# A change to a kernel

A Trainium2 kernel in raw Bass. Each change is traced through the code before it is run; then its result is given, and at the end why.

## The reference

~~~python
import numpy as np
import jax
import jax.numpy as jnp
def _softmax(x, axis=-1):
    return jax.nn.softmax(x, axis=axis)
def _gelu(x):
    return jax.nn.gelu(x, approximate=True)
def _silu(x):
    return jax.nn.silu(x)
def _sigmoid(x):
    return jax.nn.sigmoid(x)
def _layernorm(x, axis=-1, eps=1e-05):
    m = jnp.mean(x, axis=axis, keepdims=True)
    v = jnp.var(x, axis=axis, keepdims=True)
    return (x - m) / jnp.sqrt(v + eps)
def _scatter_add(tgt, idx, src, axis=0):
    return tgt.at[idx].add(src)
def _segment_sum(src, seg, n):
    return jax.ops.segment_sum(src, seg, n)
kernel_name = 'mk_adj_preln_d1_adj_r2_1e0d8c'
def setup_inputs(seed: int=0):
    np.random.seed(seed)
    _w = jnp.asarray
    def _rec_inputs():
        import jax
        import jax.numpy as jnp
        _gk = jax.random.key(seed)
        x = -0.0005207 + 1.001 * jax.random.normal(jax.random.fold_in(_gk, 1), (3327, 256), jnp.float32)
        _a = jax.random.bernoulli(jax.random.fold_in(_gk, 2), 0.00961827, (3327, 3327))
        _a = jnp.logical_or(_a, jnp.eye(3327, dtype=bool))
        _af = _a.astype(jnp.float32)
        _af = _af * jax.random.uniform(jax.random.fold_in(_gk, 3), (3327, 3327), jnp.float32, 0.05, 1)
        adj = _af
        return (x, adj)
    x, adj = _rec_inputs()
    def _L0_gnn_setup():
        import jax, jax.numpy as jnp
        import numpy as np
        N, D_IN, D_ATTN, STEPS, P_NUC, TAU = (2048, 256, 64, 2, 0.9, 1.0)
        LN_EPS = 1e-05
        def _xavier(key, shape):
            fan_in, fan_out = (shape[-2], shape[-1])
            lim = np.sqrt(6.0 / (fan_in + fan_out))
            return jax.random.uniform(key, shape, jnp.float32, -lim, lim)
        def _adj_from_feats(Xa, W1, W2, W3):
            Q = Xa @ W1
            K = Xa @ W3
            logits = Q @ W2 @ K.T / TAU
            idx = jnp.argsort(-logits, axis=1)
            vals = jnp.take_along_axis(logits, idx, axis=1)
            csum = jnp.cumsum(jax.nn.softmax(vals, axis=1), axis=1)
            k_i = jnp.sum(csum < P_NUC, axis=1) + 1
            ranks = jnp.arange(logits.shape[1])[None, :]
            keep_sorted = ranks < k_i[:, None]
            inv = jnp.argsort(idx, axis=1)
            keep = jnp.take_along_axis(keep_sorted, inv, axis=1)
            masked = jnp.where(keep, logits, -jnp.inf)
            return jax.nn.softmax(masked, axis=1)
        key = jax.random.key(seed)
        ks = jax.random.split(key, 9)
        return {'X': jax.random.normal(ks[0], (N, D_IN), jnp.float32), 'S': jax.random.uniform(ks[1], (N, N), jnp.float32), 'W1': _xavier(ks[2], (D_IN, D_ATTN)), 'W2': _xavier(ks[3], (D_ATTN, D_ATTN)), 'W3': _xavier(ks[4], (D_IN, D_ATTN)), 'U1': _xavier(ks[5], (STEPS, D_IN, D_IN)), 'U2': _xavier(ks[6], (STEPS, D_IN, D_IN)), 'U3': _xavier(ks[7], (STEPS, D_IN, D_IN)), 'gamma': jnp.ones((D_IN,), jnp.float32), 'beta': jnp.zeros((D_IN,), jnp.float32)}
    _L0_gnn_all = _L0_gnn_setup()
    _L0_gnn_in = {k: v for k, v in _L0_gnn_all.items() if k in ('W1', 'W2', 'W3', 'U1', 'U2', 'U3', 'gamma', 'beta')}
    del _L0_gnn_all
    return {'x': x, 'adj': adj, 'L0_gnn_W1': _L0_gnn_in['W1'], 'L0_gnn_W2': _L0_gnn_in['W2'], 'L0_gnn_W3': _L0_gnn_in['W3'], 'L0_gnn_U1': _L0_gnn_in['U1'], 'L0_gnn_U2': _L0_gnn_in['U2'], 'L0_gnn_U3': _L0_gnn_in['U3'], 'L0_gnn_gamma': _L0_gnn_in['gamma'], 'L0_gnn_beta': _L0_gnn_in['beta']}
def reference(x, adj, L0_gnn_W1, L0_gnn_W2, L0_gnn_W3, L0_gnn_U1, L0_gnn_U2, L0_gnn_U3, L0_gnn_gamma, L0_gnn_beta):
    import jax
    import jax.numpy as jnp
    def _L0_gnn_ref(X, S, W1, W2, W3, U1, U2, U3, gamma, beta):
        import jax, jax.numpy as jnp
        import numpy as np
        N, D_IN, D_ATTN, STEPS, P_NUC, TAU = (2048, 256, 64, 2, 0.9, 1.0)
        LN_EPS = 1e-05
        def _xavier(key, shape):
            fan_in, fan_out = (shape[-2], shape[-1])
            lim = np.sqrt(6.0 / (fan_in + fan_out))
            return jax.random.uniform(key, shape, jnp.float32, -lim, lim)
        def _adj_from_feats(Xa, W1, W2, W3):
            Q = Xa @ W1
            K = Xa @ W3
            logits = Q @ W2 @ K.T / TAU
            idx = jnp.argsort(-logits, axis=1)
            vals = jnp.take_along_axis(logits, idx, axis=1)
            csum = jnp.cumsum(jax.nn.softmax(vals, axis=1), axis=1)
            k_i = jnp.sum(csum < P_NUC, axis=1) + 1
            ranks = jnp.arange(logits.shape[1])[None, :]
            keep_sorted = ranks < k_i[:, None]
            inv = jnp.argsort(idx, axis=1)
            keep = jnp.take_along_axis(keep_sorted, inv, axis=1)
            masked = jnp.where(keep, logits, -jnp.inf)
            return jax.nn.softmax(masked, axis=1)
        n = X.shape[0]
        S = S + jnp.eye(n, dtype=X.dtype)
        Rf = S / jnp.clip(S.sum(axis=1, keepdims=True), 1e-12)
        Rb = S / jnp.clip(S.sum(axis=0), 1e-12)[:, None]
        Xf, Xb, Xa = (X, X, X)
        Z = jnp.zeros_like(X)
        for s in range(STEPS):
            A = _adj_from_feats(Xa, W1, W2, W3)
            Xf = Rf @ Xf
            Xb = Rb @ Xb
            Xa = A @ Xa
            Z = Z + (Xf @ U1[s] + Xb @ U2[s] + Xa @ U3[s])
        Y = X + Z
        mu = Y.mean(axis=-1, keepdims=True)
        var = Y.var(axis=-1, keepdims=True)
        return (Y - mu) / jnp.sqrt(var + LN_EPS) * gamma + beta
    h = jnp.maximum(_layernorm(x, axis=-1), 0.0)
    x = x + _L0_gnn_ref(h, adj, L0_gnn_W1, L0_gnn_W2, L0_gnn_W3, L0_gnn_U1, L0_gnn_U2, L0_gnn_U3, L0_gnn_gamma, L0_gnn_beta)
    return x
_drawn_inputs = setup_inputs
def setup_inputs(seed=0):
    import zlib
    import numpy as np
    out = dict(_drawn_inputs(seed))
    spreads = {'L0_gnn_gamma': (1.0, 0.2), 'L0_gnn_beta': (0.0, 0.1)}
    factors = {}
    for name, (base, spread) in spreads.items():
        noise = np.random.default_rng([zlib.crc32(name.encode()), seed]).standard_normal(out[name].shape)
        drawn = base * np.exp(spread * noise) if base else spread * noise
        out[name] = jnp.asarray(drawn.astype(out[name].dtype))
    for name, factor in factors.items():
        out[name] = (out[name] * factor).astype(out[name].dtype)
    return out
~~~

## The kernel

This version passes the check below. Parts that the changes do not touch are left out, as marked.

~~~python
from contextlib import ExitStack
import numpy as np
import concourse.bass as bass
from concourse import mybir
F32 = mybir.dt.float32
F32R = mybir.dt.float32r
BF16 = mybir.dt.bfloat16
I32 = mybir.dt.int32
ALU = mybir.AluOpType
ACT = mybir.ActivationFunctionType
AX_X = mybir.AxisListType.X
P = 128
N = 3327
NT = (N + P - 1) // P
NP = NT * P
D = 256
DH = D // P
DA = 64
TILES = 2
GROUPS = NT // TILES
HALF = NT // 2
CHUNK = 512
CHUNKS = [(c, min(CHUNK, NP - c)) for c in range(0, NP, CHUNK)]
NC = len(CHUNKS)
BLOCKS = CHUNK // P
PASSES = (NT + BLOCKS - 1) // BLOCKS
ROW = 2 * D + 2
LN_EPS = 1e-5
P_NUC = 0.9
SAMPLE = NP // 8
# ... lines 31 to 37 stand in the diff
ROUND = 1.5 * 2.0 ** 23
def gnn_program(nc, x, adjt, w1, w2d, w3d, u1, u2, u3, gamma, beta, ident_in, out):
    q_hi = nc.dram_tensor("q_hi", (NT, P, P), F32, kind="Internal").ap()
    q_lo = nc.dram_tensor("q_lo", (NT, P, P), F32, kind="Internal").ap()
    x3 = x.rearrange("(t p) d -> t p d", p=P)
    xa_dram = nc.dram_tensor("xa_dram", (NT, P, D), F32, kind="Internal").ap()
    part_dram = nc.dram_tensor("part_dram", (NT, P, 2 * D), F32, kind="Internal").ap()
    with ExitStack() as ctx:
        def sb(name, shape, dt=F32):
            return ctx.enter_context(nc.sbuf_tensor(name, shape, dt))
        def sem(name):
            return ctx.enter_context(nc.semaphore(name))
        feat = sb("feat", [P, NT, ROW])
        xa = sb("xa", [P, NT, D])
        colacc = xa[:, :, 0:P]
        kt = sb("kt", [P, NP], F32R)
        e = [[sb(f"e{s}{a}", [P, NP]) for a in range(TILES)] for s in range(2)]
        w = sb("w", [P, NP])
# ... lines 56 to 59 left out
        junk = sb("junk", [P, SAMPLE], BF16)
# ... lines 61 to 73 left out
        w2s = sb("w2s", [DA, P])
        w3s = sb("w3s", [P, DH, P])
        ident = sb("ident", [P, P])
        gb = sb("gb", [P, 2, D])
        rowsum = sb("rowsum", [P, NT])
        rrow = sb("rrow", [P, NT])
        rcol = sb("rcol", [P, NT])
        ratio = sb("ratio", [P, NT])
        bn = w[:, 0:6 * NT].rearrange("p (t k) -> p t k", k=6)
        ybn = sb("ybn", [P, TILES, 6])
        yvar = sb("yvar", [P, TILES, 2])
        ystd = sb("ystd", [P, TILES])
        yrstd = sb("yrstd", [P, TILES])
        cols = sb("cols", [P, TILES, 3])
        spare = w[:, 6 * CHUNK:]
        var = spare[:, 0:2 * NT].rearrange("p (t k) -> p t k", k=2)
        rstd = spare[:, 2 * NT:3 * NT]
# ... lines 91 to 105 stand in the diff
        c3 = sb("c3", [P, TILES, 12])
        pen = sb("pen", [P, TILES, 8])
        vg = sb("vg", [P, TILES, 8])
        unres = sb("unres", [P, 1])
        flag = sb("flag", [P, 32], I32)
        flagt = sb("flagt", [P, 32], I32)
        flagr = sb("flagr", [1, P], I32)
        flagm = sb("flagm", [1, 1], I32)
        def bank(name):
            return ctx.enter_context(nc.psum_tensor(name, [P, CHUNK], F32))
        lg = [bank("lg0"), bank("lg1")]
        tr = [bank("tr0"), bank("tr1")]
        sg = [bank("sg0"), bank("sg1")]
        ax = bank("ax")
        op = bank("op")
        loaded = sem("loaded")
        const_ready = sem("const_ready")
# ... lines 123 to 165 left out
        def per_tile(step, g, a=0):
# ... lines 167 to 200 left out
        def _(sp):
# ... lines 202 to 208 left out
            for step in range(2):
# ... lines 210 to 220 left out
                for i, (c, n) in enumerate(PREP):
# ... lines 222 to 228 left out
                def slot(g, par, end, solve, begin, step=step):
# ... lines 230 to 265 left out
        def _(pe):
            pe.wait_ge(loaded, 7 * 16)
            for step in range(2):
# ... lines 269 to 273 left out
                for i, (c, n) in enumerate(PREP):
                    for d in range(DH):
# ... lines 276 to 278 left out
                        for b in range(n // P):
                            last = pe.transpose(tr[d][:, b * P:(b + 1) * P],
                                                src[:, c // P + b, d * P:(d + 1) * P], ident[:, :])
                        last.then_inc(prep_tr, 1)
# ... lines 283 to 286 left out
                    for d in range(DH):
                        last = pe.matmul(ax[0:DA, 0:n], w1s[:, d, :], pt[d][:, 0:n], start=d == 0, stop=d == DH - 1)
                    last.then_inc(prep_q, 1)
                    for d in range(DH):
                        last = pe.matmul(sg[0][:, 0:n], w3s[:, d, :], pt[d][:, 0:n], start=d == 0, stop=d == DH - 1)
# ... lines 292 to 296 left out
                def slot(g, par, end, solve, begin, step=step):
                    def transposes(n, pairs):
                        i, sources = pairs
                        wait(pe, tr_copied, n - 1)
                        for b, s in enumerate(sources):
                            last = pe.transpose(tr[i][:, b * P:(b + 1) * P], s, ident[:, :])
                        last.then_inc(tr_done, 1)
                    if end:
                        es = e[1 - par]
                        base = entries_before(step, g - 1)
                        for a in range(TILES):
                            pe.wait_ge(kept_ready, per_tile(step, g - 1, a) + 1)
                            for k in range(PASSES + 1):
                                if k < PASSES:
                                    i = (a * PASSES + k) % 2
                                    blocks = range(k * BLOCKS, min(NT, (k + 1) * BLOCKS))
                                    transposes(base + a * PASSES + k, (i, [es[a][:, j * P:(j + 1) * P] for j in blocks]))
                                if k >= 1:
# ... lines 315 to 318 left out
                                    for b, j in enumerate(range((k - 1) * BLOCKS, min(NT, k * BLOCKS))):
                                        values = xa[:, j, :] if step else h_tile(j)
                                        last = pe.matmul(ax[:, a * D:(a + 1) * D], pt[i][:, b * P:(b + 1) * P], values,
                                                         start=j == 0, stop=j == NT - 1)
                                    last.then_inc(pt_used, 1)
                    if begin:
                        for a in range(TILES):
                            pe.wait_ge(q_loaded[a], 32 * (GROUPS * step + g + 2))
                            for k, (c, n) in enumerate(CHUNKS):
# ... lines 328 to 331 left out
                    if begin:
                        width = 2 * D if step else D + 1
                        for a in range(TILES):
                            wait(pe, gr_ready, per_tile(step, g + 1, a) - TILES + 1)
                            for half in range(2):
                                pe.wait_ge(slab_loaded[half], 16 * (per_tile(step, g + 1, a) + 1))
                                for b in range(HALF):
# ... lines 339 to 344 left out
                                    last = pe.matmul(dst, slab[half][:, b, :], rhs, start=j == 0, stop=j == NT - 1)
                                last.then_inc(slab_used, 1)
                    if end:
# ... lines 348 to 353 left out
                        for a in range(TILES):
                            grs = gr[1 - par][a]
# ... lines 356 to 362 left out
                            for k, s in enumerate(srcs):
# ... lines 364 to 366 left out
                            for k in range(banks):
# ... lines 368 to 370 left out
                                if step == 0:
# ... lines 372 to 374 left out
                                    for d in range(DH):
                                        last = pe.matmul(op[:, 0:D], pt[i][:, (2 + d) * P:(3 + d) * P], u3s[:, d, :],
                                                         start=False, stop=d == DH - 1, skip_group_check=True)
                                elif k == 0:
                                    for d in range(2 * DH):
                                        wgt = u12[:, d % DH, D:2 * D] if d < DH else u12[:, d % DH, 0:D]
                                        last = pe.matmul(op[:, 0:D], pt[i][:, d * P:(d + 1) * P], wgt, start=d == 0, stop=False)
                                else:
                                    for d in range(DH):
                                        last = pe.matmul(op[:, 0:D], pt[i][:, d * P:(d + 1) * P], u3s[:, d, :],
                                                         start=False, stop=d == DH - 1)
                                last.then_inc(pt_used, 1)
                slots(slot, pe)
        @block.scalar
        def _(act):
# ... lines 390 to 396 left out
            for step in range(2):
                for i, (c, n) in enumerate(PREP):
# ... lines 399 to 421 left out
                def slot(g, par, end, solve, begin, step=step):
# ... lines 423 to 426 left out
                    if end:
                        base = entries_before(step, g - 1)
                        for a in range(TILES):
# ... lines 430 to 434 left out
                            act.activation(xs[a][:, :], ax[:, a * D:(a + 1) * D], ACT.Copy,
                                           scale=rden[1 - par][:, a:a + 1]).then_inc(xs_ready, 1)
                    if begin:
                        es = e[1 - par]
                        for a in range(TILES):
                            if end:
                                act.wait_ge(pt_used, ax_done(step, g - 1, a))
                            for k, (c, n) in enumerate(CHUNKS):
                                i = (a * NC + k) % 2
                                m = min(n, N - c)
                                act.wait_ge(lg_done, NC * per_tile(step, g + 1, a) + k + 1)
                                act.activation(es[a][:, c:c + m], lg[i][:, 0:m], ACT.Copy).then_inc(lg_copied, 1)
                        for a in range(TILES):
                            act.wait_ge(max_ready, per_tile(step, g + 1, a) + 1)
                            act.activation(halfmax[1 - par][:, a:a + 1], negmax[1 - par][:, a:a + 1], ACT.Copy,
                                           scale=0.5).then_inc(half_ready, 1)
                            act.wait_ge(half_ready, 3 * per_tile(step, g + 1, a) + 1)
                            act.activation(junk[:, :], es[a][:, 0:SAMPLE], ACT.Exp, bias=halfmax[1 - par][:, a:a + 1],
                                           scale=0.5, accum_out=Zh[1 - par][:, a:a + 1]).then_inc(half_ready, 2)
                            act.wait_ge(half_ready, 3 * per_tile(step, g + 1, a) + 3)
                            act.activation(es[a][:, 0:N], es[a][:, 0:N], ACT.Exp, bias=negmax[1 - par][:, a:a + 1],
                                           accum_out=Z[1 - par][:, a:a + 1]).then_inc(e_ready, 1)
# ... lines 457 to 476 left out
        def _(pool):
            pool.memset(epsc[:, :], LN_EPS).then_inc(const_ready, 1)
            for s in range(2):
                for a in range(TILES):
                    pool.memset(e[s][a][:, N:NP], 0.0).then_inc(const_ready, 1)
            pool.memset(flag[:, :], 0).then_inc(const_ready, 1)
            for c in (v8, c1, c2, c3):
# ... lines 484 to 488 left out
            for step in range(2):
                def slot(g, par, end, solve, begin, step=step):
                    if solve and step == 0:
                        for a in range(TILES):
                            t = TILES * g + a
                            pool.wait_ge(gr_ready, per_tile(0, g, a) + 1)
                            pool.tensor_copy(feat[:, bass.ds(t, 1), D + 1:2 * D + 1],
                                             gr[par][a][:, 0:D].rearrange("p (t d) -> p t d", t=1)).then_inc(gr_copied, 1)
                    if begin and step == 0:
                        for a in range(TILES):
                            for half in range(2):
# ... lines 500 to 502 left out
                                pool.tensor_tensor(acc, acc, slab[half][:, :, :], ALU.add).then_inc(slab_summed, 1)
                    if end and step == 1:
                        for a in range(TILES):
# ... lines 506 to 510 left out
                            pool.tensor_tensor(y[a], y[a], gb[:, 1, :], ALU.add).then_inc(pool_chain, 1)
                            pool.wait_ge(pool_chain, n + 2)
                            pool.tensor_tensor(y[a], y[a], xres[a], ALU.add).then_inc(y_done, 1)
                slots(slot, pool)
        @block.vector
        def _(dve):
# ... lines 517 to 525 left out
            dve.reciprocal(rstd[:, :], rstd[:, :])
            dve.drain()
            dve.scalar_tensor_tensor(nmr[:, :], var[:, :, 0], -1.0, rstd[:, :], ALU.mult, ALU.mult).then_inc(std_ready, 1)
            more = dve.alloc_register("more")
            for step in range(2):
                if step:
                    dve.wait_ge(slab_summed, 2 * NT)
                    dve.tensor_reduce(colsum[:, :], colacc, AX_X, ALU.add)
                    dve.drain()
                    dve.tensor_scalar(colsum[:, :], colsum[:, :], 1.0, 1e-12, ALU.add, ALU.max)
                    dve.drain()
                    dve.reciprocal(rcol[:, :], colsum[:, :])
                    dve.drain()
                    dve.tensor_tensor(ratio[:, :], rowsum[:, :], rcol[:, :], ALU.mult)
                    dve.drain().then_inc(ratio_ready, 1)
                for i, (c, n) in enumerate(PREP):
                    dve.wait_ge(prep_hi, NC * step + i + 1)
                    dve.tensor_tensor(kt[DA:P, c:c + n], sg[0][DA:P, 0:n], k_hs[DA:P, 0:n].bitcast(F32), ALU.subtract)
                    dve.tensor_tensor(q_ls[:, i % 2, 0:n], sg[1][:, 0:n], q_hs[:, i % 2, 0:n].bitcast(F32), ALU.subtract)
                    dve.drain().then_inc(prep_lo, 1)
# ... lines 546 to 552 stand in the diff
                            dve.drain()
                    def graph():
                        for a in range(TILES):
                            t = bass.ds(TILES * g + a, 1)
                            dve.wait_ge(slab_used, sg_done(step, g, a))
                            if step == 0:
                                if not isinstance(g, int) or g >= 2:
                                    dve.wait_ge(tr_done, entries_before(0, g - 1))
                                    dve.wait_ge(gr_copied, TILES * (g - 2) + a + 1)
                                dve.tensor_scalar(T["rs"][:, a:a + 1], sg[a][:, D:D + 1], 1.0, 1e-12, ALU.add, ALU.max)
                                dve.tensor_tensor(gr[par][a][:, 0:D], sg[a][:, 0:D], feat[:, t, 0:D].rearrange("p t d -> p (t d)"), ALU.add)
                                dve.drain()
                                dve.tensor_copy(rowsum[:, t], T["rs"][:, a:a + 1])
                                dve.reciprocal(cols[:, a, 0:1], T["rs"][:, a:a + 1])
                                dve.drain()
                                dve.tensor_copy(rrow[:, t], cols[:, a, 0:1])
                                dve.tensor_scalar(gr[par][a][:, 0:D], gr[par][a][:, 0:D], cols[:, a, 0:1], None, ALU.mult)
                            else:
                                dve.wait_ge(tr_done, entries_before(1, g - 1) if not isinstance(g, int) or g >= 2 else entries_before(1, 0))
                                dve.tensor_copy(cols[:, a, 0:1], rrow[:, t])
                                dve.tensor_copy(cols[:, a, 1:2], rcol[:, t])
                                dve.tensor_tensor(gr[par][a][:, 0:D], sg[a][:, 0:D], feat[:, t, 0:D].rearrange("p t d -> p (t d)"), ALU.add)
                                dve.tensor_tensor(gr[par][a][:, D:2 * D], sg[a][:, D:2 * D], feat[:, t, D + 1:2 * D + 1].rearrange("p t d -> p (t d)"), ALU.add)
                                dve.drain()
                                dve.tensor_scalar(gr[par][a][:, 0:D], gr[par][a][:, 0:D], cols[:, a, 1:2], None, ALU.mult)
                                dve.tensor_scalar(gr[par][a][:, D:2 * D], gr[par][a][:, D:2 * D], cols[:, a, 0:1], None, ALU.mult)
                            dve.drain().then_inc(gr_ready, 1)
                    def row_max():
                        for a in range(TILES):
                            dve.wait_ge(lg_copied, NC * (per_tile(step, g + 1, a) + 1))
                            dve.tensor_reduce(negmax[1 - par][:, a:a + 1], e[1 - par][a][:, 0:N], AX_X, ALU.max,
                                              negate=True).then_inc(max_ready, 1)
                    def first_guess():
# ... lines 586 to 645 stand in the diff
                        if not first:
                            dve.tensor_tensor(T["good"][:, :], T["good"][:, :], T["force"][:, :], ALU.max)
                            dve.drain()
                        dve.tensor_tensor(T["gh"][:, :], T["good"][:, :], T["hi"][:, :], ALU.mult)
                        dve.drain()
                        if first:
                            dve.tensor_tensor(T["u"][:, :], T["gh"][:, :], tn[:, :], ALU.max)
                            dve.memset(T["res"][:, :], 0.0)
                        else:
                            dve.tensor_tensor(T["gh"][:, :], T["gh"][:, :], tn[:, :], ALU.max)
                            dve.drain()
                            dve.tensor_tensor(T["gh"][:, :], T["gh"][:, :], T["open"][:, :], ALU.mult)
                            dve.tensor_tensor(T["uold"][:, :], T["u"][:, :], T["res"][:, :], ALU.mult)
                            dve.drain()
                            dve.tensor_tensor(T["u"][:, :], T["gh"][:, :], T["uold"][:, :], ALU.add)
                        dve.drain()
                    def raise_flag(rows, top):
                        dve.tensor_reduce(unres[:, :], rows, AX_X, ALU.max)
                        dve.drain()
                        dve.tensor_scalar(flag[:, 0:1], unres[:, :], top, None, ALU.min)
                        dve.drain()
                        dve.transpose(flagt[:, :], flag[:, :])
                        dve.drain()
                        for k in range(P // 32):
                            dve.tensor_copy(flagr[0:1, 32 * k:32 * (k + 1)], flagt[32 * k:32 * k + 1, :])
                        dve.drain()
# ... lines 672 to 678 stand in the diff
                                                     ALU.is_lt, ALU.mult, accum_out=T["W"][:, a:a + 1])
                            dve.drain()
                            dve.max(v8[:, a, 4:12], w[:, 0:N])
                            dve.drain()
                        dve.tensor_tensor(c1[:, :, 4:12], v8[:, :, 4:12], v8[:, :, 3:11], ALU.add)
                        dve.tensor_tensor(T["WA"][:, :], T["W"][:, :], T["A"][:, :], ALU.subtract)
                        dve.drain()
                        dve.tensor_tensor(c2[:, :, 4:12], c1[:, :, 4:12], c1[:, :, 2:10], ALU.add)
# ... lines 687 to 734 stand in the diff
                        dve.tensor_reduce(T["tl"][:, :], pen[:, :, :], AX_X, ALU.min)
                        dve.drain()
                        dve.tensor_tensor(T["t"][:, :], T["tl"][:, :], T["u"][:, :], ALU.min)
                        dve.drain()
                        for a in range(TILES):
                            dve.scalar_tensor_tensor(vg[:, a, :], v8[:, a, 4:12], T["t"][:, a:a + 1], v8[:, a, 4:12],
                                                     ALU.is_gt, ALU.mult, accum_out=T["sgt"][:, a:a + 1])
                        dve.drain()
                    def keep():
                        for a in range(TILES):
                            dve.scalar_tensor_tensor(es[a][:, 0:N], es[a][:, 0:N], T["t"][:, a:a + 1], es[a][:, 0:N],
                                                     ALU.is_ge, ALU.mult, accum_out=T["mge"][:, a:a + 1])
                        dve.tensor_tensor(T["tail"][:, :], T["WA"][:, :], T["sgt"][:, :], ALU.subtract)
                        dve.tensor_tensor(T["za"][:, :], Z[par][:, :], T["A"][:, :], ALU.subtract)
                        dve.reciprocal(T["rec"][:, :], T["t"][:, :])
                        dve.drain()
                        dve.tensor_tensor(T["ot"][:, :], T["over"][:, :], T["X"][:, :], ALU.mult)
                        dve.drain()
                        dve.tensor_tensor(T["tail"][:, :], T["tail"][:, :], T["ot"][:, :], ALU.max)
                        dve.tensor_tensor(T["g"][:, :], T["mge"][:, :], T["za"][:, :], ALU.subtract)
                        dve.drain()
                        dve.tensor_tensor(T["g"][:, :], T["g"][:, :], T["tail"][:, :], ALU.add)
                        dve.tensor_tensor(T["need"][:, :], T["tail"][:, :], T["rec"][:, :], ALU.mult)
                        dve.drain()
                        dve.tensor_tensor(T["g"][:, :], T["g"][:, :], T["rec"][:, :], ALU.mult)
                        dve.tensor_scalar(T["need"][:, :], T["need"][:, :], 0.5, None, ALU.add)
                        dve.drain()
                        dve.tensor_scalar(T["g"][:, :], T["g"][:, :], ROUND, None, ALU.add)
                        dve.tensor_scalar(T["need"][:, :], T["need"][:, :], ROUND, None, ALU.add)
                        dve.drain()
                        dve.tensor_scalar(T["g"][:, :], T["g"][:, :], -ROUND, 1.0, ALU.add, ALU.max)
                        dve.tensor_scalar(T["need"][:, :], T["need"][:, :], -ROUND, 1.0, ALU.add, ALU.max)
                        dve.drain()
                        dve.tensor_tensor(T["need"][:, :], T["need"][:, :], T["g"][:, :], ALU.min)
                        dve.reciprocal(T["rec"][:, :], T["g"][:, :])
                        dve.drain()
                        dve.tensor_tensor(T["less"][:, :], T["g"][:, :], T["need"][:, :], ALU.subtract)
                        dve.drain()
                        if step == 0:
                            dve.reg_mov(more, raise_flag(T["less"][:, :], 1.0))
                        dve.tensor_tensor(T["less"][:, :], T["less"][:, :], T["t"][:, :], ALU.mult)
                        dve.drain()
                        dve.tensor_tensor(T["gc"][:, :], T["less"][:, :], T["rec"][:, :], ALU.mult)
                        dve.tensor_tensor(T["den"][:, :], T["mge"][:, :], T["less"][:, :], ALU.subtract)
                        dve.drain()
                        dve.reciprocal(rden[par][:, :], T["den"][:, :])
                        dve.drain()
                        def share(a):
                            dve.tensor_scalar(w[:, 0:N], es[a][:, 0:N], T["t"][:, a:a + 1], T["gc"][:, a:a + 1],
                                              ALU.is_equal, ALU.mult)
                            dve.drain()
                            dve.tensor_tensor(es[a][:, 0:N], es[a][:, 0:N], w[:, 0:N], ALU.subtract)
                            dve.drain()
                        if step == 0:
                            with dve.If(more):
# ... lines 790 to 796 left out
                    def finish():
                        for a in range(TILES):
                            t = bass.ds(TILES * (g - 1) + a, 1)
                            dve.wait_ge(op_copied, per_tile(step, g - 1, a) + 1)
                            if step == 0:
                                dve.tensor_tensor(part[a][:, 0:D], part[a][:, 0:D], feat[:, t, 0:D].rearrange("p t d -> p (t d)"),
                                                  ALU.add).then_inc(part_ready, 1)
                            else:
                                dve.wait_ge(part_loaded[a], 32 * g)
                                dve.tensor_copy(cols[:, a, 2:3], ratio[:, t])
                                dve.tensor_tensor(y[a], y[a], part[a][:, 0:D], ALU.add)
                                dve.drain()
                                dve.scalar_tensor_tensor(y[a], part[a][:, D:2 * D], cols[:, a, 2:3], y[a], ALU.mult, ALU.add)
# ... lines 810 to 813 left out
                                dve.drain().then_inc(y_var, 1)
                        if step:
                            dve.wait_ge(y_std, TILES * g)
                            dve.reciprocal(yrstd[:, :], ystd[:, :])
                            dve.drain()
                            for a in range(TILES):
                                dve.tensor_scalar(y[a], y[a], yvar[:, a, 0:1], yrstd[:, a:a + 1], ALU.subtract,
                                                  ALU.mult).then_inc(y_ready, 1)
                    if begin and not solve:
                        row_max()
                    if solve:
                        dve.wait_ge(e_ready, per_tile(step, g + 1))
                        if end:
                            dve.wait_ge(xs_ready, per_tile(step, g - 1) if not isinstance(g, int) or g >= 1 else 0)
                        first_guess()
                        for p in range(PROBES[step]):
# ... lines 830 to 839 stand in the diff
                        keep()
                    if end:
                        finish()
                slots(slot, dve)
_INS = ["x", "adjt", "w1", "w2d", "w3d", "u1", "u2", "u3", "gamma", "beta", "ident"]
def kernel(x, adj, L0_gnn_W1, L0_gnn_W2, L0_gnn_W3, L0_gnn_U1, L0_gnn_U2, L0_gnn_U3, L0_gnn_gamma, L0_gnn_beta):
    import concourse.bacc as bacc
    from concourse.bass_utils import run_bass_kernel_spmd
    x, adj = np.asarray(x), np.asarray(adj)
    w2, w3 = np.asarray(L0_gnn_W2), np.asarray(L0_gnn_W3)
    adjt = np.pad(adj, ((0, NP - N), (0, NP - N))).reshape(NT, P, NT, P).transpose(0, 3, 2, 1)
    arrays = {
        "x": np.pad(x, ((0, NP - N), (0, 0))),
        "adjt": adjt,
        "w1": np.asarray(L0_gnn_W1),
        "w2d": np.concatenate([w2, w2], axis=1),
# ... lines 856 to 869 left out
    return got.results[0]["out_0"].reshape(NP, D)[:N]
~~~

## The check

Each version is built for the chip and then run in the instruction-level simulator with its race detector on. The run must end, and the outputs must be finite and agree with the reference within bounds. A version can fail by a data race, a semaphore race, a deadlock, NaN or inf, wrong values, a read of memory that it has not written, or a refusal by the build. The simulator fills memory that was never written with NaN and refuses most reads of bytes that still belong to an earlier tile. The race detector takes semaphore waits and drains, with what follows from them, as order. Queue order serves between TensorE's matmuls and transposes, except in the row-tile case below; on another engine it does not order a compute instruction's write after an earlier compute instruction's read, whatever the distance. It also counts as data races, when nothing orders them, two engines on one PSUM bank and 32-partition quadrant, reads included; two matmuls from different row tiles of one tiling mode into one bank and quadrant; and two Pool instructions in which different Q7 cores both read or both write the same 16 partitions, the cores being counted from each operand's start partition. A wait on an engine's compute instruction covers its earlier compute instructions. Most reads of SBUF or PSUM bytes last written under another tensor's name are refused, padding included.

## Change 1, to the kernel above

~~~diff
--- before.py
+++ after.py
@@ -31,7 +31,6 @@
 PROBES = (4, 6)
 GUESS = (0.3, 0.2)
 AIM = 3.5
-BIG = 4.0
 FAR = 1e5
 NEAR = (20.0, 60.0)
 CONSTS = 11
@@ -91,15 +90,20 @@
         nmr = spare[:, 3 * NT:4 * NT]
         colsum = spare[:, 4 * NT:5 * NT]
         epsc = sb("epsc", [P, 1])
-        names = ("t0 t1 q0 q1 qa lo hi A X xb over ot hb dq dt num rec nd wid lowc lowd highc step W WA sgt tail mge "
-                 "g need less gc inwin tl good force u gh uold res open t za den rden0 rden1 rs").split()
+        kept_names = "t0 x0 t1 x1 hi X lo A".split()
+        passing = ("dt dx hb xb q over ahead ot num rec nd wid lowc highc W WA sgt tail mge "
+                   "g need less gc inwin tl good force u gh uold res open t za den rden0 rden1 rs").split()
+        names = [f"{n}/{s}" for s in range(2) for n in kept_names] + passing
         small = sb("small", [P, len(names), TILES])
-        st = {name: small[:, i, :] for i, name in enumerate(names)}
+        def numbers(s):
+            at = {n.split("/")[0]: i for i, n in enumerate(names) if n.endswith(f"/{s}") or "/" not in n}
+            return ({n: small[:, i, :] for n, i in at.items()}, {n: small[:, i:i + 2, :] for n, i in at.items() if i + 2 <= len(names)})
+        st = [numbers(s) for s in range(2)]
         negmax = [sb(f"negmax{s}", [P, TILES]) for s in range(2)]
         halfmax = [sb(f"halfmax{s}", [P, TILES]) for s in range(2)]
         Z = [sb(f"Z{s}", [P, TILES]) for s in range(2)]
         Zh = [sb(f"Zh{s}", [P, TILES]) for s in range(2)]
-        rden = [st["rden0"], st["rden1"]]
+        rden = [st[0][0]["rden0"], st[0][0]["rden1"]]
         v8 = sb("v8", [P, TILES, 12])
         c1 = sb("c1", [P, TILES, 12])
         c2 = sb("c2", [P, TILES, 12])
@@ -546,7 +550,7 @@
                 wait_queries_stored(dve, step)
                 def slot(g, par, end, solve, begin, step=step):
                     es = e[par]
-                    T = st
+                    T, T2 = st[par]
                     def each(fn):
                         for a in range(TILES):
                             fn(a)
@@ -586,60 +590,59 @@
                         z, zh = Z[par], Zh[par]
                         dve.tensor_scalar(T["A"][:, :], z[:, :], 1.0 - P_NUC, None, ALU.mult)
                         dve.reciprocal(T["rec"][:, :], zh[:, :])
-                        dve.memset(T["hi"][:, :], BIG)
-                        dve.memset(T["X"][:, :], FAR)
-                        dve.memset(T["t1"][:, :], 0.0)
-                        dve.memset(T["q1"][:, :], 0.0)
+                        dve.memset(T2["hi"][:, :, :], FAR)
+                        dve.memset(T2["t1"][:, :, :], 0.0)
                         dve.drain()
                         dve.tensor_scalar(T["lo"][:, :], T["A"][:, :], 1.0 / NP, None, ALU.mult)
                         dve.tensor_tensor(T["nd"][:, :], z[:, :], T["rec"][:, :], ALU.mult)
-                        dve.drain()
-                        dve.tensor_scalar(T["num"][:, :], T["nd"][:, :], GUESS[step] * (SAMPLE / NP) ** 2, None, ALU.mult)
-                        dve.drain()
-                        dve.tensor_tensor(T["num"][:, :], T["num"][:, :], T["nd"][:, :], ALU.mult)
+                        dve.tensor_scalar(T["x1"][:, :], T["A"][:, :], -1.0, None, ALU.mult)
+                        dve.drain()
+                        dve.scalar_tensor_tensor(T["num"][:, :], T["nd"][:, :], GUESS[step] * (SAMPLE / NP) ** 2,
+                                                 T["nd"][:, :], ALU.mult, ALU.mult)
                         dve.drain()
                         dve.tensor_tensor(T["t0"][:, :], T["num"][:, :], T["lo"][:, :], ALU.max)
                         dve.drain()
-                    def bounds(ready, tb):
-                        dve.tensor_scalar(T["dq"][:, :], T["dq"][:, :], 1e-30, None, ALU.max)
+                    def next_t(now, before):
+                        t, x = T[f"t{now}"], T[f"x{now}"]
+                        tx, txb = T2[f"t{now}"], T2[f"t{before}"]
+                        dve.tensor_scalar(T["ahead"][:, :], x[:, :], 0.0, None, ALU.is_le)
+                        dve.tensor_tensor(T2["dt"][:, :, :], tx[:, :, :], txb[:, :, :], ALU.subtract)
+                        dve.scalar_tensor_tensor(T["num"][:, :], t[:, :], AIM, x[:, :], ALU.mult, ALU.subtract)
+                        dve.drain()
+                        dve.tensor_tensor(T["ot"][:, :], T["ahead"][:, :], t[:, :], ALU.mult)
+                        for k in range(2):
+                            dve.scalar_tensor_tensor(T2["hb"][:, k, :], T["ahead"][:, :], FAR, tx[:, k, :], ALU.mult, ALU.add)
+                        dve.scalar_tensor_tensor(T2["dt"][:, :, :], T2["dt"][:, :, :], -1.0, T2["dt"][:, :, :], ALU.mult, ALU.max)
+                        dve.drain()
+                        dve.tensor_tensor(T["lo"][:, :], T["lo"][:, :], T["ot"][:, :], ALU.max)
+                        dve.tensor_tensor(T2["hi"][:, :, :], T2["hi"][:, :, :], T2["hb"][:, :, :], ALU.min)
+                        dve.tensor_scalar(T["dx"][:, :], T["dx"][:, :], 1e-20, None, ALU.max)
                         dve.tensor_tensor(T["nd"][:, :], T["dt"][:, :], T["num"][:, :], ALU.mult)
                         dve.drain()
-                        dve.reciprocal(T["rec"][:, :], T["dq"][:, :])
+                        secant(t, T[f"t{before}"])
+                    def secant(t, tn):
+                        dve.reciprocal(T["rec"][:, :], T["dx"][:, :])
                         dve.tensor_tensor(T["wid"][:, :], T["hi"][:, :], T["lo"][:, :], ALU.subtract)
-                        dve.drain()
-                        dve.tensor_tensor(T["step"][:, :], T["nd"][:, :], T["rec"][:, :], ALU.mult)
-                        dve.tensor_scalar(T["lowd"][:, :], T["lo"][:, :], 1.5, None, ALU.mult)
                         dve.drain()
                         dve.scalar_tensor_tensor(T["lowc"][:, :], T["wid"][:, :], 0.1, T["lo"][:, :], ALU.mult, ALU.add)
                         dve.scalar_tensor_tensor(T["highc"][:, :], T["wid"][:, :], 0.9, T["lo"][:, :], ALU.mult, ALU.add)
-                        dve.tensor_tensor(T["step"][:, :], T["step"][:, :], ready[:, :], ALU.add)
-                        dve.drain()
-                        dve.tensor_tensor(T["lowc"][:, :], T["lowc"][:, :], T["lowd"][:, :], ALU.min)
-                        dve.tensor_tensor(T["step"][:, :], T["step"][:, :], T["highc"][:, :], ALU.min)
-                        dve.drain()
-                        dve.tensor_tensor(tb[:, :], T["step"][:, :], T["lowc"][:, :], ALU.max)
+                        for a in range(TILES):
+                            dve.tensor_scalar(T["num"][:, a:a + 1], T["rec"][:, a:a + 1], T["nd"][:, a:a + 1], t[:, a:a + 1],
+                                              ALU.mult, ALU.add)
+                        dve.drain()
+                        dve.scalar_tensor_tensor(T["lowc"][:, :], T["lo"][:, :], 1.5, T["lowc"][:, :], ALU.mult, ALU.min)
+                        dve.drain()
+                        for a in range(TILES):
+                            dve.tensor_scalar(tn[:, a:a + 1], T["num"][:, a:a + 1], T["highc"][:, a:a + 1],
+                                              T["lowc"][:, a:a + 1], ALU.min, ALU.max)
                         dve.drain()
                     def probe(p):
-                        t, tb = T[f"t{p % 2}"], T[f"t{1 - p % 2}"]
-                        q, qb = T[f"q{p % 2}"], T[f"q{1 - p % 2}"]
+                        t = T[f"t{p % 2}"]
                         each(lambda a: dve.scalar_tensor_tensor(
-                            w[:, 0:N], es[a][:, 0:N], t[:, a:a + 1], es[a][:, 0:N], ALU.is_le, ALU.mult, accum_out=q[:, a:a + 1]))
-                        dve.tensor_tensor(T["over"][:, :], q[:, :], T["A"][:, :], ALU.is_le)
-                        dve.tensor_tensor(T["dq"][:, :], q[:, :], qb[:, :], ALU.subtract)
-                        dve.tensor_tensor(T["dt"][:, :], t[:, :], tb[:, :], ALU.subtract)
-                        dve.tensor_tensor(T["qa"][:, :], q[:, :], T["A"][:, :], ALU.subtract)
-                        dve.drain()
-                        dve.tensor_tensor(T["ot"][:, :], T["over"][:, :], t[:, :], ALU.mult)
-                        dve.scalar_tensor_tensor(T["hb"][:, :], T["over"][:, :], BIG, t[:, :], ALU.mult, ALU.add)
-                        dve.scalar_tensor_tensor(T["xb"][:, :], T["over"][:, :], FAR, T["qa"][:, :], ALU.mult, ALU.add)
-                        dve.scalar_tensor_tensor(T["dq"][:, :], T["dq"][:, :], -1.0, T["dq"][:, :], ALU.mult, ALU.max)
-                        dve.scalar_tensor_tensor(T["dt"][:, :], T["dt"][:, :], -1.0, T["dt"][:, :], ALU.mult, ALU.max)
-                        dve.scalar_tensor_tensor(T["num"][:, :], t[:, :], AIM, T["qa"][:, :], ALU.mult, ALU.subtract)
-                        dve.drain()
-                        dve.tensor_tensor(T["lo"][:, :], T["lo"][:, :], T["ot"][:, :], ALU.max)
-                        dve.tensor_tensor(T["hi"][:, :], T["hi"][:, :], T["hb"][:, :], ALU.min)
-                        dve.tensor_tensor(T["X"][:, :], T["X"][:, :], T["xb"][:, :], ALU.min)
-                        bounds(t, tb)
+                            w[:, 0:N], es[a][:, 0:N], t[:, a:a + 1], es[a][:, 0:N], ALU.is_le, ALU.mult, accum_out=T["q"][:, a:a + 1]))
+                        dve.tensor_tensor(T[f"x{p % 2}"][:, :], T["q"][:, :], T["A"][:, :], ALU.subtract)
+                        dve.drain()
+                        next_t(p % 2, 1 - p % 2)
                     def choose(tn, first):
                         dve.scalar_tensor_tensor(T["good"][:, :], T["hi"][:, :], NEAR[step], T["X"][:, :], ALU.mult, ALU.is_ge)
                         dve.drain()
@@ -672,7 +675,7 @@
                         dve.tensor_reduce(flagm[:, :], flagr[:, :], AX_X, ALU.max)
                         dve.drain()
                         return dve.value_load(flagm[0:1, 0:1], min_val=0, max_val=1)
-                    def window():
+                    def window(last):
                         u = T["u"]
                         for a in range(TILES):
                             dve.scalar_tensor_tensor(w[:, 0:N], es[a][:, 0:N], u[:, a:a + 1], es[a][:, 0:N],
@@ -687,48 +690,50 @@
                         dve.tensor_scalar(T["over"][:, :], T["WA"][:, :], 0.0, None, ALU.is_le)
                         dve.drain()
                         dve.tensor_tensor(c3[:, :, 4:12], c2[:, :, 4:12], c2[:, :, 0:8], ALU.add)
-                        dve.tensor_tensor(T["hb"][:, :], T["over"][:, :], T["good"][:, :], ALU.is_gt)
+                        dve.tensor_tensor(T["gh"][:, :], T["over"][:, :], T["good"][:, :], ALU.is_gt)
                         dve.drain()
                         dve.tensor_tensor(T["inwin"][:, :], c3[:, :, 11], T["WA"][:, :], ALU.is_ge)
                         dve.drain()
-                        dve.tensor_tensor(T["inwin"][:, :], T["inwin"][:, :], T["hb"][:, :], ALU.subtract)
+                        dve.tensor_tensor(T["inwin"][:, :], T["inwin"][:, :], T["gh"][:, :], ALU.subtract)
                         dve.drain()
                         dve.tensor_tensor(T["res"][:, :], T["res"][:, :], T["inwin"][:, :], ALU.max)
                         dve.drain()
                         dve.tensor_scalar(T["open"][:, :], T["res"][:, :], -1.0, 1.0, ALU.mult, ALU.add)
                         dve.drain()
-                        dve.reg_mov(more, raise_flag(T["open"][:, :], 1.0))
+                        if last:
+                            dve.reg_mov(more, raise_flag(T["open"][:, :], 1.0))
                     def go_on():
-                        last = (PROBES[step] - 1) % 2
-                        last_t, last_q, next_t = f"t{last}", f"q{last}", f"t{1 - last}"
-                        dve.tensor_tensor(T["ot"][:, :], T["over"][:, :], T["u"][:, :], ALU.mult)
-                        dve.scalar_tensor_tensor(T["hb"][:, :], T["over"][:, :], BIG, v8[:, :, 11], ALU.mult, ALU.add)
+                        now = (PROBES[step] - 1) % 2
+                        txn = T[f"t{1 - now}"]
                         for a in range(TILES):
                             dve.scalar_tensor_tensor(vg[:, a, :], v8[:, a, 4:12], v8[:, a, 11:12], v8[:, a, 4:12],
                                                      ALU.is_gt, ALU.mult, accum_out=T["sgt"][:, a:a + 1])
-                        dve.tensor_tensor(T["dq"][:, :], T["W"][:, :], T[last_q][:, :], ALU.subtract)
-                        dve.tensor_tensor(T["dt"][:, :], T["u"][:, :], T[last_t][:, :], ALU.subtract)
+                        dve.tensor_tensor(T["ot"][:, :], T["over"][:, :], T["u"][:, :], ALU.mult)
+                        dve.scalar_tensor_tensor(T["hb"][:, :], T["over"][:, :], FAR, v8[:, :, 11], ALU.mult, ALU.add)
+                        dve.tensor_tensor(T["dt"][:, :], T["u"][:, :], T2[f"t{now}"][:, 0, :], ALU.subtract)
+                        dve.tensor_tensor(T["dx"][:, :], T["WA"][:, :], T2[f"t{now}"][:, 1, :], ALU.subtract)
                         dve.scalar_tensor_tensor(T["num"][:, :], T["u"][:, :], AIM, T["WA"][:, :], ALU.mult, ALU.subtract)
                         dve.tensor_tensor(T["force"][:, :], v8[:, :, 10], v8[:, :, 11], ALU.is_equal)
                         dve.drain()
                         dve.tensor_tensor(T["xb"][:, :], T["WA"][:, :], T["sgt"][:, :], ALU.subtract)
                         dve.tensor_tensor(T["force"][:, :], T["force"][:, :], T["over"][:, :], ALU.max)
-                        dve.scalar_tensor_tensor(T["dq"][:, :], T["dq"][:, :], -1.0, T["dq"][:, :], ALU.mult, ALU.max)
-                        dve.scalar_tensor_tensor(T["dt"][:, :], T["dt"][:, :], -1.0, T["dt"][:, :], ALU.mult, ALU.max)
-                        dve.tensor_copy(T[last_q][:, :], T["W"][:, :])
-                        dve.tensor_copy(T[last_t][:, :], T["u"][:, :])
+                        dve.scalar_tensor_tensor(T2["dt"][:, :, :], T2["dt"][:, :, :], -1.0, T2["dt"][:, :, :], ALU.mult, ALU.max)
+                        dve.tensor_copy(T[f"x{now}"][:, :], T["WA"][:, :])
+                        dve.tensor_copy(T[f"t{now}"][:, :], T["u"][:, :])
+                        dve.tensor_tensor(T["lo"][:, :], T["lo"][:, :], T["ot"][:, :], ALU.max)
                         dve.drain()
                         dve.scalar_tensor_tensor(T["xb"][:, :], T["over"][:, :], FAR, T["xb"][:, :], ALU.mult, ALU.add)
-                        dve.tensor_tensor(T["lo"][:, :], T["lo"][:, :], T["ot"][:, :], ALU.max)
-                        dve.tensor_tensor(T["hi"][:, :], T["hi"][:, :], T["hb"][:, :], ALU.min)
-                        dve.drain()
-                        dve.tensor_tensor(T["X"][:, :], T["X"][:, :], T["xb"][:, :], ALU.min)
-                        bounds(T["u"], T[next_t])
-                        choose(T[next_t], False)
-                        window()
+                        dve.tensor_scalar(T["dx"][:, :], T["dx"][:, :], 1e-20, None, ALU.max)
+                        dve.tensor_tensor(T["nd"][:, :], T["dt"][:, :], T["num"][:, :], ALU.mult)
+                        dve.drain()
+                        dve.tensor_tensor(T2["hi"][:, :, :], T2["hi"][:, :, :], T2["hb"][:, :, :], ALU.min)
+                        dve.drain()
+                        secant(T[f"t{now}"], txn)
+                        choose(txn, False)
+                        window(True)
                     def threshold():
                         for a in range(TILES):
-                            dve.tensor_scalar(pen[:, a, :], c3[:, a, 3:11], T["WA"][:, a:a + 1], BIG, ALU.is_ge, ALU.mult)
+                            dve.tensor_scalar(pen[:, a, :], c3[:, a, 3:11], T["WA"][:, a:a + 1], FAR, ALU.is_ge, ALU.mult)
                         dve.drain()
                         dve.tensor_tensor(pen[:, :, :], pen[:, :, :], v8[:, :, 4:12], ALU.add)
                         dve.drain()
@@ -830,10 +835,11 @@
                             probe(p)
                             if p == 0:
                                 graph()
+                        choose(T[f"t{PROBES[step] % 2}"], True)
+                        window(False)
                         if begin:
                             row_max()
-                        choose(T[f"t{PROBES[step] % 2}"], True)
-                        window()
+                        go_on()
                         with dve.While(more):
                             go_on()
                         threshold()
~~~

### Trace

1. Inventory, in the diff's order.
- `BIG` (4.0) is removed; `FAR` (1e5) takes its places.
- `small` gets a new name list: eight kept names per side, the rest shared. `numbers(s)` makes `T` (one `[P, 2]` row per name) and `T2` (two adjacent rows). `rden` is taken from `st[0][0]`.
- `slot` binds `T, T2 = st[par]`.
- `first_guess`, `bounds` and `probe` are rewritten as `first_guess`, `next_t`, `secant`, `probe`.
- `window(last)` uses `gh` as scratch and raises the flag only if `last`.
- `go_on` works on pairs; `threshold` adds `FAR` instead of `BIG`.
- The solve order becomes probes, `choose`, `window(False)`, `row_max`, `go_on()`, `While`.
- No semaphore, PSUM bank or DMA changes.

2. Do the pairs line up? Side 0 has t0=0, x0=1, t1=2, x1=3, hi=4, X=5, lo=6, A=7, and side 1 has 8 to 15. Shared names start at 16: dt, dx, hb, xb are 16 to 19. So `T2["t0"]` is (t0, x0), `T2["hi"]` is (hi, X), `T2["dt"]` is (dt, dx) and `T2["hb"]` is (hb, xb), as used. The guard `i + 2 <= len(names)` drops only `rs`.
- Printed uses need W, WA, sgt, tail, mge, g, need, less, gc, inwin, tl, good, force, u, gh, uold, res, open, t, za, den, rs; all are listed. The removed q0, q1, qa, dq, lowd and step have no printed use left. Left-out lines cannot be checked.

3. Space: 47 names become 16 + 38 = 54, so 7 × 2 × 4 = 56 bytes per partition. The total cannot be formed because allocations are left out; the growth is small.

4. `first_guess`. A and rec are written, `T2["hi"]` and `T2["t1"]` are memset, then a drain follows. Next, lo, nd and x1 = -A read drained values; x1's memset is before the drain. After another drain `num` reads nd, and after a third `t0` reads num and lo. The virtual first point is now (t=0, x=-A), the old (t=0, q=0) with A subtracted.

5. `probe`: is q read straight after its accumulation? The `each` helper prints `dve.drain()` indented beneath `fn(a)`, inside its loop, so each pass over `w` and each q column is drained. Then x = q - A, and another drain before `next_t`.

6. `next_t`, by drain interval.
- First: ahead, (dt, dx) and num are written from t, x and the previous pair.
- Second: ot, hb, xb, and the in-place absolute value of (dt, dx). The loop over k gives hb = ahead·FAR + t and xb = ahead·FAR + x.
- Third: lo, (hi, X), the clamp on dx, and nd = dt·num. The clamp touches row 17 and nd reads row 16, so they are disjoint.
- `secant`: rec and wid; drain; lowc, highc and num; drain; lowc; drain; tn; drain. num is overwritten one drain after nd read it. tn is the other t, last read in the first interval. Every write after a read has a drain between.
- Pointer scalars nd, t, highc and lowc are fp32 `[P, 1]` SBUF columns on the same partitions as their inputs, which is legal.

7. Does hi = 1e5 instead of 4 break the numbers? Take padded row 3327: its logits are all equal, so e = 1, Z = 3327, A = 332.7 and t0 = 0.3. Probe 0: q = 0, x = x1 = -332.7, dx is clamped to 1e-20, nd ≈ 100, and the product 1e22 is finite. It is cut to highc ≈ 9e4. Probe 1: q = 3327, x = 2994, hi = 9e4, X = 2994. Later probes fall by 0.9 each. The largest product is about 9e4 · 3.2e5 · 1e20 ≈ 3e30, below fp32's limit, so no inf.

8. The same row onward. `good` = hi·20 ≥ 2994 is true, so u = hi. The window gives WA = 2994 against a top-eight sum of 8, so the row stays open. `go_on`: force = 1 (ties), hb = v8[11] = 1, sgt = 0, so hi = 1 and X = 2994. u = max(1, tn) = 1. With `is_lt`, W = 0, WA = -332.7, over = 1 and good = 1, so inwin = 1 and the row resolves. In `threshold` every pen is FAR, tl = 1e5 and t = min(tl, u) = 1. Correct.

9. A row whose probes are all ahead now has hi = FAR and X ≈ FAR, so `good` is true, where 4·20 ≥ 1e5 was false. u = FAR gives W = Z, WA = 0.9Z and over = 0. Either the top eight contain the threshold, or `go_on` pulls hi down to the eighth value. That is a valid bracket, costing extra trips only. For flat rows the secant first jumps low to lowc and then has ordinary points, so the loop still closes.

10. Does `FAR + v8` lose precision that matters? In `threshold` unflagged entries add 0, so they stay exact; flagged ones are only rejected by the min. In `hb` and `xb` the FAR branch is never the chosen minimum for valid data: e ≤ 1 and x ≤ 3327.

11. `go_on` run unconditionally: resolved rows must survive it. u becomes gh·open + u·res = u, and res takes a max with inwin. For an over row hb and xb carry FAR, so X, which `keep` reads as over·X, is unchanged. For a row that is not over, X is multiplied by 0. dt = 0 gives nd = 0, with no NaN.

12. `go_on` drains. The first interval reads t_now and x_now; their overwrites by u and WA come after a drain. xb is finished, a drain passes, and then (hi, X) takes the pair minimum. `secant` uses t_now, a drained copy of u. `force` and `open` are written before `choose(txn, False)` reads them. `gh` in `window` is written after `choose`'s closing drain and read after another.

13. Flag: `window(False)` skips `raise_flag`, but the unconditional `go_on` ends with `window(True)`, which sets `more` before `While`. `raise_flag` is emitted as often as before.

14. `row_max` moved behind `window(False)`. It waits on `lg_copied`, which ScalarE raises after PE's logits; the printed waits there (`lg_done`, `q_loaded`, `pt_used`) need nothing the moved DVE code posts in between. It touches e[1-par] and negmax[1-par], while the window touches e[par]. No cycle and no new overlap. The Trainium skill's warning that the DRAIN flush alone does not make a same-engine read-after-write safe is met by explicit `dve.drain()` calls.

15. Weighing: no fault is established. The riskiest new access is `T2["hi"]` minimum `T2["hb"]`, closed by the pair layout and the drains before it. The residue is left-out lines naming removed entries, and slow flat rows. The forecast is a pass.

Verdict before the run: it passes the check (chance of passing: 86 in 100).

### Result

The version passed the check.

## Why change 1 passed

A near version produced NaN or inf:

~~~text
NonfiniteError: small has 5 nonfinite elements, 3.90625%
~~~

From that version to this one:

~~~diff
--- before.py
+++ after.py
@@ -617,5 +617,5 @@
                         dve.tensor_tensor(T["lo"][:, :], T["lo"][:, :], T["ot"][:, :], ALU.max)
                         dve.tensor_tensor(T2["hi"][:, :, :], T2["hi"][:, :, :], T2["hb"][:, :, :], ALU.min)
-                        dve.tensor_scalar(T["dx"][:, :], T["dx"][:, :], 1e-30, None, ALU.max)
+                        dve.tensor_scalar(T["dx"][:, :], T["dx"][:, :], 1e-20, None, ALU.max)
                         dve.tensor_tensor(T["nd"][:, :], T["dt"][:, :], T["num"][:, :], ALU.mult)
                         dve.drain()
@@ -724,5 +724,5 @@
                         dve.drain()
                         dve.scalar_tensor_tensor(T["xb"][:, :], T["over"][:, :], FAR, T["xb"][:, :], ALU.mult, ALU.add)
-                        dve.tensor_scalar(T["dx"][:, :], T["dx"][:, :], 1e-30, None, ALU.max)
+                        dve.tensor_scalar(T["dx"][:, :], T["dx"][:, :], 1e-20, None, ALU.max)
                         dve.tensor_tensor(T["nd"][:, :], T["dt"][:, :], T["num"][:, :], ALU.mult)
                         dve.drain()
~~~

The easiest break is overflow in `secant`. `hi` now starts at `FAR` = 1e5, not `BIG` = 4, so a row can probe far above every entry. Row 3327 does: t goes 0.3, 9e4, 8.1e4. The second and third probes both sum the whole row, so `dx` is exactly 0 and only its clamp keeps the reciprocal finite. Then `dt` is 9e3 and `num` about 2.8e5, so `nd` is about 2.5e9. The clamp `1e-20` makes `rec` 1e20 and the product about 2.5e29, below fp32's limit of about 3.4e38. `highc` then cuts the result.

The near version had `1e-30` at both clamps. The same row gives 2.5e39, which is inf. The message reports 5 nonfinite elements in `small`, and 3.90625% is 5/128, one column of 128 partitions. That fits the per-column `dve.tensor_scalar(T["num"][:, a:a + 1], ...)`, likely the write that made them; the message does not name it. Five partitions are five rows, so row 3327 alone does not account for the count. The later `min` with `highc` would hide the inf, yet the check refuses it on the way.

The kernel before also clamped at `1e-30`. There, for this row, `BIG` kept `dt` below 4 and `num` between about -3000 and 350, so the product stayed within about 1.2e34. The rule comes from fp32 range, the code's constants and the check.

On a chip. No chip run of this version is shown, and a pass in the simulator leaves that open.

The trace in hindsight. The forecast was right. Step 7 decided it: it followed row 3327 to `highc` and multiplied by the clamp's 1e20.

Step 7 is false at "The largest product is about 9e4 · 3.2e5 · 1e20 ≈ 3e30": when `dt` is 9e4, `dx` is 3327; the clamp acts one trip later, at 9e3 · 2.8e5 · 1e20 ≈ 2.5e29.

Step 10 is false at "the FAR branch is never the chosen minimum": at probe 0 of row 3327, `xb` is 1e5 − 332.7 = 99667.3, below the initial `X` of 1e5, so it is chosen. Probe 1 replaces it with 2994.

Step 9 is false at "For flat rows the secant first jumps low to lowc": row 3327 is flat, its `nd` is positive and its `dx` is clamped, so it first jumps up to `highc`, as step 7 says.

Step 6 is false, without harm, at "num is overwritten one drain after nd read it": two drains stand between them, one at the end of `next_t`'s third interval and one after `wid`.

The pass settles the doubts of step 15 for these inputs: left-out uses of removed names, and slow flat rows.

To carry over. When a search bracket's sentinel is enlarged, recompute numerator times the reciprocal of the clamped denominator for a row whose two probes give the same sum: a clamp safe under the old bound can overflow before a later `min` cuts the value.
